# A change to a kernel

A Trainium2 kernel in raw Bass. Each change is traced through the code before it is run; then its result is given, and at the end why.

## The inputs

From the reference program:

~~~python
kernel_name = 'mk_prb_d4_jaxref_r8_4db829'
~~~

The reference program's inputs, by name, type and shape:

~~~text
L0_attn_x: float32 [4, 512, 256]
L0_attn_Wq: float32 [256, 256]
L0_attn_bq: float32 [256]
L0_attn_Wk: float32 [256, 256]
L0_attn_bk: float32 [256]
L0_attn_Wv: float32 [256, 256]
L0_attn_bv: float32 [256]
L0_attn_Wo: float32 [256, 256]
L0_attn_bo: float32 [256]
L0_ffn_w_gate_up: float32 [2048, 256]
L0_ffn_w_proj: float32 [256, 1024]
L1_attn_Wq: float32 [256, 256]
L1_attn_Wk: float32 [256, 256]
L1_attn_Wv: float32 [256, 256]
L1_attn_Wo: float32 [256, 256]
L1_attn_conv_w: float32 [256, 4]
L1_attn_conv_b: float32 [256]
L1_attn_Wig: float32 [256, 256]
L1_attn_b_ig: float32 [256]
L1_attn_Wog: float32 [256, 256]
L1_attn_b_og: float32 [256]
L1_attn_Wg: float32 [16, 256]
L1_attn_b_g: float32 [16]
L1_attn_gn_w: float32 [256]
L1_attn_gn_b: float32 [256]
L1_attn_mn_w: float32 [256]
L1_attn_mn_b: float32 [256]
L1_ffn_input_ids: int32 [4, 128]
L1_ffn_gate_w: float32 [16, 256]
L1_ffn_gate_b: float32 [16]
L1_ffn_W1: float32 [16, 176, 256]
L1_ffn_W3: float32 [16, 176, 256]
L1_ffn_W2: float32 [16, 256, 176]
L1_ffn_Ws1: float32 [176, 256]
L1_ffn_Ws3: float32 [176, 256]
L1_ffn_Ws2: float32 [256, 176]
L2_attn_wq: float32 [256, 256]
L2_attn_wk: float32 [256, 256]
L2_attn_wv: float32 [256, 256]
L2_attn_wo: float32 [256, 256]
L2_ffn_gate_cp: float32 [2033]
L2_ffn_up_cp: float32 [2033]
L2_ffn_down_cp: float32 [2033]
L3_attn_Wq: float32 [256, 256]
L3_attn_bq: float32 [256]
L3_attn_Wk: float32 [256, 256]
L3_attn_bk: float32 [256]
L3_attn_Wv: float32 [256, 256]
L3_attn_bv: float32 [256]
L3_attn_Wo: float32 [256, 256]
L3_attn_bo: float32 [256]
L3_ffn_router_w: float32 [8, 256]
L3_ffn_shared_gate: float32 [176, 256]
L3_ffn_shared_up: float32 [176, 256]
L3_ffn_shared_down: float32 [256, 176]
L3_ffn_w_gate: float32 [8, 176, 256]
L3_ffn_w_up: float32 [8, 176, 256]
L3_ffn_w_down: float32 [8, 256, 176]
~~~

## The kernel

This version passes the check below. Parts that the changes do not touch are left out, as marked.

~~~python
from contextlib import ExitStack
import numpy as np
import concourse.bass as bass
from concourse import mybir
from concourse.alu_op_type import AluOpType as ALU
ACT = mybir.ActivationFunctionType
AX = mybir.AxisListType
F32 = mybir.dt.float32
F32R = mybir.dt.float32r
BF16 = mybir.dt.bfloat16
I32 = mybir.dt.int32
U32 = mybir.dt.uint32
P = 128
BATCH, T, C = 4, 512, 256
KC = C // P
TT = T // P
NT = BATCH * TT
H, D = 16, 16
G = H // 4
STEPS = BATCH * G
STACK = 64
# ... lines 22 to 26 left out
HID = 4 * C
J = HID // P
I = 176
E1, CAP = 16, 128
SLOTS = E1 * CAP
E3 = 8
CH = E3 + E3 // 2
NEG = -1e30
class Count:
    def __init__(self, nc, ctx, name, by=1):
        self.sem, self.by, self.n, self.base = ctx.enter_context(nc.semaphore(name)), by, 0, 0
    def up(self):
        self.n += self.by
        return self.sem, self.by
    def now(self):
        return self.sem, self.n
    def at(self, events):
        return self.sem, self.base + events * self.by
class Banks:
# ... lines 46 to 52 left out
        at = {}
# ... lines 54 to 62 left out
    def tile(self, key):
        return self.psum[:, self.place[key][0], :]
# ... lines 65 to 67 left out
    def free(self, key):
        bank, turn = self.place[key]
        return self.emptied[bank], turn
    def fill(self, key):
        return self.filled[self.place[key][0]], 1
    def full(self, key):
        bank, turn = self.place[key]
        return self.filled[bank], turn
    def drain(self, key):
        return self.emptied[self.place[key][0]], 1
    def done(self, key):
        bank, turn = self.place[key]
# ... lines 80 to 85 stand in the diff
        out.append(item)
        if n % every == every - 1:
            out, side = out + side[:each], side[each:]
    return out + side
def carry_out(order, parts):
    for item in order:
        part = parts.get(item[0])
        if part is not None:
            part(*item[1:])
class Place:
    pass
# ... lines 97 to 101 left out
def turned(pe, out, blocks, ident):
    last = None
    for n, block in enumerate(blocks):
        last = pe.transpose(out[:, n * P:(n + 1) * P], block, ident)
    return last
class Kernel:
    def __init__(self, nc, ctx, d):
        self.nc, self.ctx, self.d = nc, ctx, d
# ... lines 110 to 117 stand in the diff
    def begin(self, order, rings):
        for c in self.counts.values():
            c.base = c.n
        self.banks.seat_all(order, rings)
EVENTS = ("dve_step", "act_step", "pool_step",
          "variance", "rstd", "normed", "high_cut", "low_cut", "gate_made", "tanh", "squared", "summed", "inverse_rms", "residual_added",
          "raw_made", "stacked", "k_extra_in", "rows_made", "weighed",
          "w16", "magnitude", "sign", "restored", "ternary_made",
# ... lines 126 to 132 stand in the diff
    out = w_out[:, :, :].rearrange("p (a b) c -> p a (b c)", b=2)
    return jobs + [(d["ffn0_out"][:, k, :], out[:, k, :]) for k in range(4)]
# ... lines 135 to 137 left out
def ternary_sync(k, st, jobs):
    sp, c = k.nc.sync, k.counts
    def ternary(n):
        if n >= DEPTH:
            sp.wait_ge(*c["w16"].at(n - DEPTH + 1))
        sp.dma_start(st.raw[n % DEPTH][:, :], jobs[n][0]).then_inc(*st.raw_in[n % DEPTH].up())
    carry_out(ternary_order(jobs), {"ternary": ternary})
def ternary_scalar(k, st, jobs):
    act, c = k.nc.scalar, k.counts
    def ternary(n):
# ... lines 148 to 151 left out
        act.copy(t.w16[:, :], st.raw[n % DEPTH][:, :]).then_inc(*c["w16"].up())
# ... lines 153 to 157 left out
    pe, c, banks = k.nc.tensor, k.counts, k.banks
    pe.wait_ge(*k.loads["constants_cast"].now())
    def ternary(n):
        key = ("ternary", n)
# ... lines 162 to 166 left out
    dve, c, banks = k.nc.vector, k.counts, k.banks
    def ternary(n):
        key, t = ("ternary", n), st.tern[n % DEPTH]
# ... lines 170 to 172 left out
        dve.scalar_tensor_tensor(t.mask[:, :], t.scale[:, :], 257.0 / 512, t.mag[:, :], ALU.mult, ALU.is_lt).then_inc(*c["dve_step"].up())
        dve.wait_ge(*c["dve_step"].now())
        dve.tensor_tensor(t.what[:, :], t.mask[:, :], t.scale[:, :], ALU.mult).then_inc(*c["dve_step"].up())
        dve.wait_ge(*c["dve_step"].now())
        dve.tensor_tensor(t.diff[:, :], t.what[:, :], t.mag[:, :], ALU.subtract).then_inc(*c["dve_step"].up())
# ... lines 178 to 191 left out
        sb = lambda *a: k.sb(ctx, *a)
        st = Place()
        ident, st.groups = sb("ident_loaded", [P, P]), sb("groups", [P, P], BF16)
        st.raw = [sb(f"tern_raw{i}", [P, 512]) for i in range(DEPTH)]
        st.raw_in = [k.load(f"tern_raw_in{i}") for i in range(DEPTH)]
        st.tern = []
# ... lines 198 to 209 left out
        nc.vector.tensor_copy(k.ident_r[:, :], ident[:, :]).then_inc(*c["dve_step"].up())
# ... lines 211 to 225 left out
def load_weights(k, n):
    loaded, at = k.load(f"weights{n}"), 0
    for name in weight_names(k.d, n):
        _, kc, m = k.d[name].shape
        k.w[name] = k.places[n % 2][:, at:at + kc * m].rearrange("p (k m) -> p k m", k=kc)
        at += kc * m
        k.nc.sync.dma_start(k.w[name], k.d[name]).then_inc(*loaded.up())
def stream_buffers(k, ctx):
    k.streams += 1
    sb = lambda name, *a: k.sb(ctx, f"{name}_{k.streams}", *a)
    st = Place()
    st.stats, st.moments, st.rstd = sb("stats", [P, TT, 6]), sb("moments", [P, TT, 2]), sb("rstd", [P, TT])
    st.xn, st.xnT, st.rowsT = sb("xn", [P, TT, C]), sb("xnT", [P, KC, T]), sb("rowsT", [P, KC, T])
    return st
def vector_stats(k, st, b):
    dve, c = k.nc.vector, k.counts
    for tt in range(TT):
        dve.bn_stats(st.stats[:, tt, :], k.x[:, b * TT + tt, :]).then_inc(*c["dve_step"].up())
    for tt in range(TT):
        dve.wait_ge(*c["dve_step"].now())
        dve.bn_aggr(st.moments[:, tt, :], st.stats[:, tt, :]).then_inc(*c["dve_step"].up())
    dve.wait_ge(*c["dve_step"].now())
    if b > 0:
        dve.wait_ge(*c["rstd"].at(b))
    dve.tensor_scalar(st.rstd[:, :], st.moments[:, :, 1], EPS, None, ALU.add).then_inc(*c["variance"].up())
def gpsimd_rstd(k, st, b):
    pool, c = k.nc.gpsimd, k.counts
    pool.wait_ge(*c["variance"].at(b + 1))
    pool.tensor_tensor(st.rstd[:, :], st.rstd[:, :], k.minus_half[:, 0:TT], ALU.pow).then_inc(*c["rstd"].up())
# ... lines 255 to 257 left out
    for tt in range(TT):
# ... lines 259 to 261 left out
    pe, banks = k.nc.tensor, k.banks
    turned(pe, banks.tile(key), [rows[:, tt, kc * P:(kc + 1) * P] for tt in range(TT)], k.ident).then_inc(*banks.fill(key))
def vector_add(k, x_turn, b, tt, key, psum, scale=None):
    dve, banks = k.nc.vector, k.banks
    xt = k.x[:, b * TT + tt, :]
    dve.wait_ge(*banks.full(key))
    if (b, tt) in x_turn:
# ... lines 269 to 273 left out
    x_turn[b, tt] = banks.done(key)
def attention_buffers(k, ctx, block):
    nc, c = k.nc, k.counts
    sb = lambda name, *a: k.sb(ctx, f"{name}_{block}", *a)
    st = Place()
    st.stats, st.moments, st.rstd = sb("stats", [P, TT, 6]), sb("moments", [P, TT, 2]), sb("rstd", [P, TT])
    st.xn, st.xnT, st.rowsT = sb("xn", [P, TT, C]), [sb(f"xnT{i}", [P, KC, T]) for i in range(2)], sb("rowsT", [P, KC, T])
    st.raw = sb("raw", [P, 2 * G, TT, 4 * D])
    st.stack = [sb(f"stack{i}", [P, 2 * K_ROWS + 3 * D]) for i in range(2)]
    st.qsT, st.ksT = ([sb(f"{n}sT{i}", [P, 2, T], F32R) for i in range(3)] for n in "qk")
    st.v = [sb(f"v{i}", [P, TT, H, 32]) for i in range(2)]
    st.max, st.inv_sum = sb("max", [P, 2, TT, 4]), sb("inv_sum", [P, H])
    st.probs = [sb(f"probs{i}", [P, 2, T]) for i in range(4)]
    st.acc_sb, st.heads_out = sb("acc_sb", [P, T]), sb("heads_out", [P, KC, TT, P])
    for engine, step, t, v in ((nc.vector, c["dve_step"], st.stack[0], st.v[0]), (nc.gpsimd, c["pool_step"], st.stack[1], st.v[1])):
# ... lines 289 to 314 left out
        at = (b + 1) * G
# ... lines 316 to 322 left out
    pe, c, banks = k.nc.tensor, k.counts, k.banks
    def turn_xn(b):
        key = ("turn_xn", b)
        pe.wait_ge(*banks.free(key))
        pe.wait_ge(*c["normed"].at((b + 1) * TT))
        for kc in range(KC):
# ... lines 329 to 331 left out
        key = ("proj", b, tt)
        pe.wait_ge(*banks.free(key))
        pe.wait_ge(*banks.done(("turn_xn", b)))
        tokens = [st.xnT[b % 2][:, kc, tt * P:(tt + 1) * P] for kc in range(KC)]
# ... lines 336 to 353 left out
        key = ("max", s, hp, qt)
# ... lines 355 to 367 left out
        key, q0 = ("score", s, kt, hp), kt * P if causal else 0
# ... lines 369 to 381 left out
        key, b, g, q0 = ("sum", s), s // G, s % G, kt * P if causal else 0
# ... lines 383 to 394 left out
        key = ("heads", s)
# ... lines 396 to 399 left out
        key = ("turn_heads", b)
        pe.wait_ge(*banks.free(key))
        pe.wait_ge(*banks.done(("heads", (b + 1) * G - 1)))
        for kc in range(KC):
# ... lines 404 to 406 left out
        key = ("out", b)
        pe.wait_ge(*banks.free(key))
        pe.wait_ge(*banks.done(("turn_heads", b)))
        for tt in range(TT):
# ... lines 411 to 415 left out
    act, c, banks = k.nc.scalar, k.counts, k.banks
    def turn_q(s):
        key = ("turn_q", s)
# ... lines 419 to 423 left out
        key = ("turn_k", s)
# ... lines 425 to 429 left out
        key = ("turn_max", s)
# ... lines 431 to 433 left out
        key, n, q0 = ("score", s, kt, hp), pair_no(s, kt, hp), kt * P if causal else 0
# ... lines 435 to 439 left out
        key = ("sum", s)
# ... lines 441 to 445 left out
        key = ("turn_heads", b)
# ... lines 447 to 452 left out
    dve, c, banks = k.nc.vector, k.counts, k.banks
# ... lines 454 to 460 left out
        key = ("proj", b, tt)
# ... lines 462 to 473 left out
        rows, b, g = st.stack[s % 2], s // G, s % G
        raw = st.raw[:, :, :, :].rearrange("p (s g) t e -> p s g (t e)", s=2)[:, :, g, :].rearrange("p s (n d) -> p s n d", d=D)
# ... lines 476 to 479 left out
        dve.tensor_copy(stacked(rows, 0, 0).bitcast(F32R), raw).then_inc(*c["dve_step"].up())
        dve.wait_ge(*c["dve_step"].now())
        dve.tensor_copy(stacked(rows, 2 * D, D).bitcast(F32R), raw).then_inc(*c["dve_step"].up())
        dve.tensor_tensor(stacked(rows, D, 2 * D).bitcast(F32R), raw, stacked(rows, 0, 0), ALU.subtract).then_inc(*c["stacked"].up())
    def max_(s, hp, qt):
        key, n = ("max", s, hp, qt), (qt + 1) * P
        top = st.max[:, s % 2, qt, 2 * hp:2 * hp + 2]
# ... lines 487 to 497 left out
        top = st.max[:, s % 2, :, :].rearrange("p t h -> p (t h)")
# ... lines 499 to 504 left out
        dve.tensor_scalar(cols[:, :, AUG + 2].bitcast(F32R), top, -1.0, None, ALU.mult).then_inc(*c["dve_step"].up())
# ... lines 506 to 508 left out
        key, b, g = ("heads", s), s // G, s % G
# ... lines 510 to 521 left out
        key, xt = ("out", b), k.x[:, b * TT:(b + 1) * TT, :]
# ... lines 523 to 527 left out
    pool, c, banks = k.nc.gpsimd, k.counts, k.banks
# ... lines 529 to 537 left out
    dve.tensor_scalar(bias[:, 0, :], bias[:, 0, :], 0.25, None, ALU.mult).then_inc(*c["dve_step"].up())
    dve.wait_ge(*loaded.now())
    dve.tensor_scalar(wqk[:, :, 0:C], wqk[:, :, 0:C], 0.25, None, ALU.mult).then_inc(*c["dve_step"].up())
# ... lines 541 to 544 left out
        at = b * G
# ... lines 546 to 557 left out
    sp, load, inbox = k.nc.sync, k.load("load0"), k.load("inbox_zeroed")
# ... lines 559 to 566 left out
    pe, c, banks = k.nc.tensor, k.counts, k.banks
# ... lines 568 to 573 left out
    def up(b, j):
        half(("up", b, j), b, HID + j * P)
    def mean_square(b):
        key = ("mean_square", b)
        pe.wait_ge(*banks.free(key))
        pe.wait_ge(*c["summed"].at((b + 1) * J))
        for tt in range(TT):
# ... lines 581 to 583 left out
        key = ("down", b, tt)
# ... lines 585 to 591 left out
    act, c, banks = k.nc.scalar, k.counts, k.banks
    act.wait_ge(*k.loads["inbox_zeroed"].now())
    def turn_xn(b):
        key = ("turn_xn", b)
# ... lines 596 to 601 left out
        key, n = ("gate", b, j), b * J + j
# ... lines 603 to 617 left out
    dve, c, banks = k.nc.vector, k.counts, k.banks
# ... lines 619 to 627 left out
    def up(b, j):
        key, h = ("up", b, j), st.h[(b * J + j) % 2][:, :]
        dve.wait_ge(*banks.full(key))
        dve.wait_ge(*banks.done(("gate", b, j)))
        dve.tensor_tensor(h, banks.tile(key), h, ALU.mult).then_inc(*banks.drain(key))
# ... lines 633 to 718 left out
    def up(b, j):
        half(("up", b, j), b, I + j * P, shared_rows(j))
# ... lines 721 to 728 left out
ROUTE = ("logits", "route_exp", "route_log", "route_score", "route_top", "route_weight", "count", "send")
# ... lines 730 to 1082 left out
    def up(b, j):
        key, h = ("up", b, j), st.hT[0:shared_rows(j), j, :]
        dve.wait_ge(*banks.full(key))
        dve.wait_ge(*banks.done(("gate", b, j)))
        dve.tensor_tensor(h, banks.tile(key)[0:shared_rows(j), :], h, ALU.mult).then_inc(*banks.drain(key))
# ... lines 1088 to 1093 left out
def block1_gpsimd(k, st, order, sent):
    pool, c, banks = k.nc.gpsimd, k.counts, k.banks
    def kv(b):
# ... lines 1097 to 1101 left out
        pool.tensor_tensor(st.inflow[:, :, :], st.qk[:, :, C:2 * C], st.v1[:, :, :], ALU.mult).then_inc(*c["kv"].up())
# ... lines 1103 to 1106 left out
    def send(b):
        pool.wait_ge(*c["slots_made"].at(b + 1))
        for tt in range(TT):
            for n in range(2):
# ... lines 1111 to 1117 stand in the diff
    for step in range(E1 + 3):
        out += [(stages[n], step - n) for n in (3, 2, 1, 0) if 0 <= step - n < E1]
# ... lines 1120 to 1146 stand in the diff
    def turn_hidden(e):
        key, h = ("turn_hidden", e), st.hidden[e % EXPERT_TURN]
        pe.wait_ge(*banks.free(key))
        pe.wait_ge(*banks.done(("unit", e)))
        pe.transpose(banks.tile(key)[:, 0:P], h[:, 0:P], k.ident)
        pe.transpose(banks.tile(key)[0:I - P, P:2 * P], h[:, P:I], k.ident).then_inc(*banks.fill(key))
    def expert_out(e):
        key, hT = ("expert_out", e), st.hT[e % EXPERT_TURN]
# ... lines 1155 to 1162 stand in the diff
        act.wait_ge(*banks.full(key))
        if e >= EXPERT_TURN:
            act.wait_ge(*banks.full(("unit", e - EXPERT_TURN)))
        act.copy(st.tokensT[e % EXPERT_TURN][:, :, :], banks.tile(key)[:, 0:C].rearrange("p (k t) -> p k t", k=KC)).then_inc(*banks.drain(key))
    def unit(e):
        key = ("unit", e)
        act.wait_ge(*banks.full(key))
        if e >= EXPERT_TURN:
            act.wait_ge(*banks.full(("turn_hidden", e - EXPERT_TURN)))
        act.activation(st.hidden[e % EXPERT_TURN][:, :], banks.tile(key)[:, 0:I], ACT.Silu).then_inc(*c["silu"].up())
# ... lines 1173 to 1181 stand in the diff
        dve.wait_ge(*c["silu"].at(e + 1))
        dve.tensor_tensor(h, banks.tile(key)[:, I:2 * I], h, ALU.mult).then_inc(*banks.drain(key))
    def turn_hidden(e):
        key, hT = ("turn_hidden", e), st.hT[e % EXPERT_TURN]
        dve.wait_ge(*banks.full(key))
        if e >= EXPERT_TURN:
# ... lines 1188 to 1194 stand in the diff
               ("gate_bias", [P, 2 * C], d["gate_bias"].partition_broadcast(P)), ("mn_w", [P, C], d["mn_w"].partition_broadcast(P)),
               ("mn_b", [P, C], d["mn_b"].partition_broadcast(P)), ("gn_w", [P, C], d["gn_w"].partition_broadcast(P)),
               ("gn_b", [P, C], d["gn_b"].partition_broadcast(P)), ("route_bias", [P, E1], d["route_bias"].partition_broadcast(P)),
               ("expert_iota", [P, E1], d["expert_iota"]), ("spare", [P, TT, 2], d["spare"]))
    tiles = {}
    for name, shape, source in sources:
        tiles[name] = k.sb(ctx, name, shape)
        nc.sync.dma_start(tiles[name][tuple([slice(None)] * len(shape))], source).then_inc(*load.up())
# ... lines 1203 to 1210 left out
    nc.sync.wait_ge(*load.now())
    nc.sync.wait_ge(*cast.now())
def route_buffers(k, ctx):
    sb, r = lambda *a: k.sb(ctx, *a), Place()
    r.logits, r.z, r.u, r.log, r.um1, r.scores, r.ranked = (sb(f"route_{n}", [P, TT * E1]) for n in ("logits", "z", "u", "log", "um1", "scores", "ranked"))
    r.top, r.top_at = sb("route_top", [P, TT, 8]), sb("route_top_at", [P, TT, 8], U32)
    r.expert, r.weight, r.position, r.fits = (sb(f"route_{n}", [P, TT, 2]) for n in ("expert", "weight", "position", "fits"))
# ... lines 1218 to 1233 stand in the diff
            block1_constants(k, st, ctx)
# ... lines 1235 to 1240 stand in the diff
            k.begin(order, BLOCK1_RINGS)
            x_turn = {}
            block1_tensor(k, st, order)
            block1_scalar(k, st, order)
            block1_vector(k, st, order, x_turn, sent)
# ... lines 1246 to 1349 stand in the diff
            main += [("scores", b, qt), ("turn_probs", b, qt)]
        main += [("context", b, mc) for mc in range(KC)] + [("out", b, tt) for tt in range(TT)]
        side = []
# ... lines 1353 to 1359 stand in the diff
BLOCK2_RINGS = {"turn_xn": SCORE, "proj": SCORE, "v": SCORE, "scores": PROB, "turn_probs": SCORE, "context": SCORE, "out": SCORE,
                "gate": GATE, "up": UP, "down": GATE}
def block2_tensor(k, st, order):
    pe, c, banks = k.nc.tensor, k.counts, k.banks
    wqk, wv, wo = (k.w[n] for n in ("wqk2", "wv2", "wo2"))
    def turn_xn(b, kc):
        key = ("turn_xn", b, kc)
        pe.wait_ge(*banks.free(key))
        pe.wait_ge(*c["normed"].at((b + 1) * TT))
        tensor_turn(k, st.xn, key, kc)
    def proj(b, part, mc):
        key, c0 = ("proj", b, part, mc), part * C + mc * P
# ... lines 1372 to 1374 left out
        products(pe, banks.tile(key), [(wqk[:, kc, c0:c0 + P], st.xnT[:, kc, :]) for kc in range(KC)]).then_inc(*banks.fill(key))
    def v(b, tt):
        key = ("v", b, tt)
        pe.wait_ge(*banks.free(key))
        products(pe, banks.tile(key)[:, 0:C], [(st.xnT[:, kc, tt * P:(tt + 1) * P], wv[:, kc, :]) for kc in range(KC)]).then_inc(*banks.fill(key))
    def scores(b, qt):
# ... lines 1381 to 1386 left out
    def turn_probs(b, qt):
# ... lines 1388 to 1390 left out
        turned(pe, banks.tile(key), [st.probs[:, qt, kt * P:(kt + 1) * P] for kt in range(TT)], k.ident).then_inc(*banks.fill(key))
# ... lines 1392 to 1412 left out
    def up(b, j):
        half(("up", b, j), b, HID + j * P)
# ... lines 1415 to 1422 left out
def block2_scalar(k, st, order):
    act, c, banks = k.nc.scalar, k.counts, k.banks
    def turn_xn(b, kc):
# ... lines 1426 to 1430 left out
        act.copy(st.xnT[:, kc, :], banks.tile(key)).then_inc(*banks.drain(key))
    def proj(b, part, mc):
# ... lines 1433 to 1436 left out
        act.copy((st.qT, st.kT)[part][:, mc, :], banks.tile(key)).then_inc(*banks.drain(key))
    def scores(b, qt):
# ... lines 1439 to 1442 left out
        act.activation(st.probs[:, qt, :], banks.tile(key), ACT.Exp, bias=st.top[:, qt:qt + 1], scale=1.0 / 16,
                       accum_out=st.total[:, qt:qt + 1]).then_inc(*banks.drain(key))
    def turn_probs(b, qt):
# ... lines 1446 to 1449 left out
        act.copy(st.probsT[:, :, qt * P:(qt + 1) * P], banks.tile(key).rearrange("p (k q) -> p k q", k=TT)).then_inc(*banks.drain(key))
    def context(b, mc):
# ... lines 1452 to 1455 left out
        act.copy(st.rowsT[:, mc, :], banks.tile(key)).then_inc(*banks.drain(key))
    def gate(b, j):
        key, n = ("gate", b, j), b * J + j
        act.wait_ge(*banks.full(key))
        if n >= 2:
            act.wait_ge(*c["hidden_low"].at(n - 1))
        act.activation(st.unit[:, j % 2, :], banks.tile(key), ACT.Tanh, scale=0.5).then_inc(*c["tanh"].up())
# ... lines 1463 to 1468 stand in the diff
                dve.wait_ge(*banks.full(("turn_xn", b - 1, kc)))
        vector_norm(k, st, b)
    def cut(b, kc):
        dve.wait_ge(*banks.done(("turn_xn", b, kc)))
        if b > 0:
            dve.wait_ge(*banks.full(("up", b - 1, J - 1)))
            dve.wait_ge(*c["low_cut"].at(b * KC))
        dve.tensor_copy(st.high[:, kc, :], st.xnT[:, kc, :]).then_inc(*c["high_cut"].up())
# ... lines 1477 to 1482 left out
    def scores(b, qt):
        key, top, total = ("scores", b, qt), st.top[:, qt:qt + 1], st.total[:, qt:qt + 1]
        dve.wait_ge(*banks.full(key))
        dve.tensor_reduce(top, banks.tile(key), AX.X, ALU.max).then_inc(*c["dve_step"].up())
        dve.wait_ge(*c["dve_step"].now())
        dve.tensor_scalar(top, top, -1.0 / 16, None, ALU.mult).then_inc(*c["top_found"].up())
    def turn_probs(b, qt):
        probs, total = st.probs[:, qt, :], st.total[:, qt:qt + 1]
        dve.wait_ge(*banks.done(("scores", b, qt)))
        dve.reciprocal(total, total).then_inc(*c["dve_step"].up())
        dve.wait_ge(*c["dve_step"].now())
        dve.tensor_scalar(probs, probs, total, None, ALU.mult).then_inc(*c["weighted"].up())
    def out(b, tt):
        vector_add(k, x_turn, b, tt, ("out", b, tt), banks.tile(("out", b, tt))[:, 0:C])
    def gate(b, j):
        key, h = ("gate", b, j), st.unit[:, j % 2, :]
        dve.wait_ge(*c["tanh"].at(b * J + j + 1))
        dve.scalar_tensor_tensor(h, h, 1.0, banks.tile(key), ALU.add, ALU.mult).then_inc(*banks.drain(key))
    def up(b, j):
        key, h = ("up", b, j), st.unit[:, j % 2, :]
        dve.wait_ge(*banks.full(key))
        dve.wait_ge(*banks.done(("gate", b, j)))
        dve.tensor_tensor(h, banks.tile(key), h, ALU.mult).then_inc(*banks.drain(key))
        dve.wait_ge(*banks.done(key))
        if b > 0:
            dve.wait_ge(*banks.full(("down", b - 1, TT - 1)))
# ... lines 1509 to 1518 stand in the diff
            pool.wait_ge(*banks.full(("up", b - 1, J - 1)))
        pool.tensor_tensor(st.low[:, kc, :], st.xnT[:, kc, :], st.high[:, kc, :].bitcast(F32), ALU.subtract).then_inc(*c["low_cut"].up())
    def up(b, j):
        pool.wait_ge(*c["hidden_high"].at(b * J + j + 1))
# ... lines 1523 to 1569 stand in the diff
    for b in range(BATCH):
        at = b * G
        first, step = (at - G + 1.40, 0.15) if b > 0 else (-2.9, 0.05)
# ... lines 1573 to 1577 left out
        for n, (name, _, j) in enumerate(units):
            first = at + (0.42 + 0.21 * n if n < 4 else 1.23 + 0.21 * (n - 4))
# ... lines 1580 to 1584 left out
def block3_sync(k, st, order):
    sp, c, banks = k.nc.sync, k.counts, k.banks
    def comb(b):
        sp.wait_ge(*banks.done(("comb", b)))
# ... lines 1589 to 1813 left out
def build(nc, d, out):
    with ExitStack() as ctx:
# ... lines 1816 to 1824 left out
        k.inbox = nc.dram_tensor("inbox", (SLOTS + 2 * BATCH * T, C), F32).ap()
        k.outbox = nc.dram_tensor("outbox", (SLOTS, C), F32).ap()
        k.comb = [nc.dram_tensor(f"comb{b}", (E3, T), BF16).ap() for b in range(BATCH)]
        k.slots, k.slot_weights = sb("slots", [P, BATCH * 2 * TT], I32), sb("slot_weights", [P, BATCH * 2 * TT])
        with ExitStack() as weights:
            k.w_in, k.w_out = k.sb(weights, "ffn0_in", [P, KC, 2 * HID], F32R), k.sb(weights, "ffn0_out", [P, J, C], F32R)
            setup(k)
            block0(k)
# ... lines 1833 to 1840 stand in the diff
        nc.sync.wait_ge(*stored.now())
def chunked(a):
    return np.ascontiguousarray(a.reshape(-1, P, a.shape[-1]).transpose(1, 0, 2))
def constants():
    i = np.arange(P)
    ident = np.eye(P, dtype=np.float32)
# ... lines 1847 to 1852 left out
    high = (bits & np.uint32(0xFFFFF000)).view(np.float32)
# ... lines 1854 to 1860 left out
    q, powers, crossed = spline_tables()
# ... lines 1862 to 1868 left out
def spline_places():
    points, n = 2033, HID * C
    t = np.linspace(0.0, points - 1.0, n, dtype=np.float64)
    i = np.clip(np.floor(t).astype(np.int64), 0, points - 2)
    first = i[::P]
    return points, t, i.reshape(-1, P), first
def spline_tables():
    points, t, i, first = spline_places()
# ... lines 1877 to 1967 left out
~~~

## The check

Each version is built for the chip and then run in the instruction-level simulator with its race detector on. The run must end, and the outputs must be finite and agree with the reference within bounds. A version can fail by a data race, a semaphore race, a deadlock, NaN or inf, wrong values, a read of memory that it has not written, or a refusal by the build. The simulator fills memory that was never written with NaN and refuses most reads of bytes that still belong to an earlier tile.

## Change 1, to the kernel above

~~~diff
--- before.py
+++ after.py
@@ -80,6 +80,7 @@
         return self.emptied[bank], turn + 1
 PROB, SCORE, GATE, UP = (0, 1), (2, 3, 4), (7,), (5,)
 SCORES, WORK, SUMS, SINGLE = (0,), (2, 4), (6,), (7,)
+SPLINE_BANKS = (5, 7)
 def blend(main, side, every, each=1):
     out, side = [], list(side)
     for n, item in enumerate(main):
@@ -110,8 +111,8 @@
         self.banks = Banks(nc, ctx, ctx.enter_context(nc.psum_tensor("bank", [P, 8, 512], F32)))
         self.counts = {name: Count(nc, ctx, name) for name in EVENTS}
         self.loads, self.streams = {}, 0
-    def sb(self, ctx, name, shape, dt=F32):
-        return ctx.enter_context(self.nc.sbuf_tensor(name, shape, dt))
+    def sb(self, ctx, name, shape, dt=F32, side=None):
+        return ctx.enter_context(self.nc.sbuf_tensor(name, shape, dt, side=side))
     def load(self, name):
         self.loads[name] = Count(self.nc, self.ctx, name, 16)
         return self.loads[name]
@@ -126,7 +127,7 @@
           "convolved", "conv_made", "queried", "kv", "gates_made", "norm_squared", "norm_summed", "norm_rooted", "inflow_made",
           "centred", "group_squared", "group_summed", "group_rooted", "group_scaled", "group_weighted", "gated",
           "route_exp", "route_plus", "route_log", "softplus", "route_scores", "load_made", "slots_made", "silu",
-          "cubics", "spline_split", "combined", "top_found", "weighted", "hidden_high", "hidden_low",
+          "cubics", "cubic_high", "spline_split", "combined", "top_found", "weighted", "hidden_high", "hidden_low",
           "x16", "sine", "cosine", "rotated", "comb_made", "hidden16")
 def ternary_jobs(d, w_in, w_out):
     jobs = [(d["ffn0_in"][:, k, c:c + 512], w_in[:, k, c:c + 512]) for k in range(KC) for c in range(0, 2 * HID, 512)]
@@ -1111,7 +1112,79 @@
                 pool.indirect_dma_start(k.inbox[:, :], bass.IndirectOffsetOnAxis(ap=st.route.slots[:, tt, n:n + 1], axis=0),
                                         st.xn[:, tt, :], None).then_inc(*sent.up())
     carry_out(order, {"stats": lambda b: gpsimd_rstd(k, st, b), "kv": kv, "group_scale": group_scale, "send": send})
-EXPERT_TURN = 8
+RUNS, SPLINE_W, SPLINE_K = 2 * HID, 512, 16
+SPLINE_INNER = (KC, KC, J)
+def spline_order():
+    out = [("points", 0), ("points", 1)]
+    for n in range(3):
+        out += [("run", n, c0, part) for c0 in range(0, RUNS, SPLINE_W) for part in range(2)] + [("split", n)]
+        if n == 0:
+            out.append(("points", 2))
+    return out
+def blend_after(first, main, n, every):
+    return first[:n] + blend(main, first[n:], every)
+def joined(*parts):
+    return {name: part for some in parts for name, part in some.items()}
+SPLINE_RINGS = {"run": SPLINE_BANKS}
+def spline_tensor(k, st):
+    pe, c, banks = k.nc.tensor, k.counts, k.banks
+    def run(n, c0, part):
+        key, r0 = ("run", n, c0, part), 64 * (n % 2) + 32 * part
+        if (n, c0, part) == (0, 0, 0):
+            pe.wait_ge(*st.loaded.now())
+        pe.wait_ge(*banks.free(key))
+        pe.wait_ge(*c["cubics"].at(n + 1))
+        pe.matmul(banks.tile(key), st.powers[r0:r0 + SPLINE_K, :], st.points[r0:r0 + SPLINE_K, c0:c0 + SPLINE_W],
+                  start=True, stop=True).then_inc(*banks.fill(key))
+    return {"run": run}
+def spline_target(st, n, c0):
+    inner = SPLINE_INNER[n]
+    dest = st.raw[:, :].rearrange("p (c o) -> p c o", c=inner).rearrange("p c o -> p o c")
+    return dest[:, c0 // inner:(c0 + SPLINE_W) // inner, :], lambda ap: ap.rearrange("p (o c) -> p o c", c=inner)
+def spline_halves(ffn2, n):
+    w_in, w_out = ffn2
+    return ([w[:, :, 0:HID] for w in w_in], [w[:, :, HID:2 * HID] for w in w_in], [w[:, :, :] for w in w_out])[n]
+def spline_grid(st, n):
+    return st.raw[:, :].rearrange("p (c o) -> p c o", c=SPLINE_INNER[n])
+def spline_scalar(k, st, ffn2):
+    act, c, banks = k.nc.scalar, k.counts, k.banks
+    def run(n, c0, part):
+        key = ("run", n, c0, part)
+        if part == 0:
+            target, grid = spline_target(st, n, c0)
+            act.wait_ge(*banks.full(key))
+            if n > 0:
+                act.wait_ge(*c["spline_split"].at(n))
+            act.copy(target, grid(banks.tile(key))).then_inc(*banks.drain(key))
+    def split(n):
+        for c0 in range(0, RUNS, SPLINE_W):
+            act.wait_ge(*banks.done(("run", n, c0, 1)))
+        act.copy(spline_halves(ffn2, n)[0], spline_grid(st, n)).then_inc(*c["cubic_high"].up())
+    return {"run": run, "split": split}
+def spline_vector(k, st):
+    dve, c, banks = k.nc.vector, k.counts, k.banks
+    def points(n):
+        rows = slice(64 * (n % 2), 64 * (n % 2) + 48)
+        if n == 0:
+            dve.wait_ge(*st.q_in.now())
+        dve.wait_ge(*st.points_in.at(2 if n < 2 else 3))
+        dve.tensor_tensor(st.points[rows, :], st.points[rows, :], st.q[rows, :], ALU.mult).then_inc(*c["cubics"].up())
+    def run(n, c0, part):
+        key = ("run", n, c0, part)
+        if part == 1:
+            target, grid = spline_target(st, n, c0)
+            dve.wait_ge(*banks.full(key))
+            dve.wait_ge(*banks.done(("run", n, c0, 0)))
+            dve.copy_predicated(target, grid(st.crossed[:, c0:c0 + SPLINE_W]), grid(banks.tile(key))).then_inc(*banks.drain(key))
+    return {"points": points, "run": run}
+def spline_gpsimd(k, st, ffn2):
+    pool, c = k.nc.gpsimd, k.counts
+    def split(n):
+        high, low = spline_halves(ffn2, n)
+        pool.wait_ge(*c["cubic_high"].at(n + 1))
+        pool.tensor_tensor(low, spline_grid(st, n), high.bitcast(F32), ALU.subtract).then_inc(*c["spline_split"].up())
+    return {"split": split}
+EXPERT_TURN, EXPERT_RESULTS = 3, 4
 def experts_order():
     stages = ("turn_tokens", "unit", "turn_hidden", "expert_out")
     out = []
@@ -1120,27 +1193,42 @@
     return out
 EXPERTS_RINGS = {"turn_tokens": SCORE, "unit": PROB, "turn_hidden": SCORE, "expert_out": PROB}
 EXPERT_LOADS = 4
+EXPERTS_AT_ONCE = E1 // EXPERT_LOADS
 def experts_sync(k, st, order, sent, out):
-    sp, banks = k.nc.sync, k.banks
+    sp, c, banks, d = k.nc.sync, k.counts, k.banks, k.d
     sp.wait_ge(*sent.now())
-    per = E1 // EXPERT_LOADS
-    for n, load in enumerate(st.tokens_in):
-        sp.dma_start(st.tokens[:, n * per:(n + 1) * per, :], k.inbox[n * per * CAP:(n + 1) * per * CAP, :].rearrange("(e p) c -> p e c", p=P)).then_inc(*load.up())
+    def tokens(n):
+        part = k.inbox[n * EXPERTS_AT_ONCE * CAP:(n + 1) * EXPERTS_AT_ONCE * CAP, :]
+        if n >= 2:
+            sp.wait_ge(*banks.full(("turn_tokens", (n - 1) * EXPERTS_AT_ONCE - 1)))
+        sp.dma_start(st.tokens[n % 2][:, :, :], part.rearrange("(e p) c -> p e c", p=P)).then_inc(*st.tokens_in[n % 2].up())
+    def points(n):
+        if n == 2:
+            sp.wait_ge(*banks.full(("run", 0, RUNS - SPLINE_W, 1)))
+            sp.wait_ge(*banks.full(("run", 0, RUNS - SPLINE_W, 0)))
+            sp.dma_start(st.points[0:48, :], d["points2"]).then_inc(*st.points_in.up())
     def expert_out(e):
         sp.wait_ge(*banks.done(("expert_out", e)))
-        sp.dma_start(k.outbox[e * CAP:(e + 1) * CAP, :], st.result[:, e, :]).then_inc(*out.up())
-    carry_out(order, {"expert_out": expert_out})
-    sp.wait_ge(*out.now())
-def experts_tensor(k, st, order):
+        sp.dma_start(k.outbox[e * CAP:(e + 1) * CAP, :], st.result[:, e % EXPERT_RESULTS, :]).then_inc(*out[e % EXPERT_RESULTS].up())
+        if e % EXPERTS_AT_ONCE == 0 and e // EXPERTS_AT_ONCE + 2 < EXPERT_LOADS:
+            tokens(e // EXPERTS_AT_ONCE + 2)
+    tokens(0)
+    tokens(1)
+    carry_out(order, {"expert_out": expert_out, "points": points})
+    for o in out:
+        sp.wait_ge(*o.now())
+def experts_tensor(k, st):
     pe, c, banks = k.nc.tensor, k.counts, k.banks
-    pe.wait_ge(*k.loads["experts1_loaded"].now())
     def turn_tokens(e):
         key = ("turn_tokens", e)
         pe.wait_ge(*banks.free(key))
-        pe.wait_ge(*st.tokens_in[e * EXPERT_LOADS // E1].now())
-        turned(pe, banks.tile(key), [st.tokens[:, e, kc * P:(kc + 1) * P] for kc in range(KC)], k.ident).then_inc(*banks.fill(key))
+        load = e // EXPERTS_AT_ONCE
+        pe.wait_ge(*st.tokens_in[load % 2].at(load // 2 + 1))
+        turned(pe, banks.tile(key), [st.tokens[load % 2][:, e % EXPERTS_AT_ONCE, kc * P:(kc + 1) * P] for kc in range(KC)], k.ident).then_inc(*banks.fill(key))
     def unit(e):
         key = ("unit", e)
+        if e == 0:
+            pe.wait_ge(*k.loads["experts1_loaded"].now())
         pe.wait_ge(*banks.free(key))
         pe.wait_ge(*banks.done(("turn_tokens", e)))
         products(pe, banks.tile(key)[:, 0:2 * I], [(st.tokensT[e % EXPERT_TURN][:, kc, :], st.w_in[:, e * KC + kc, :]) for kc in range(KC)]).then_inc(*banks.fill(key))
@@ -1155,8 +1243,8 @@
         pe.wait_ge(*banks.free(key))
         pe.wait_ge(*banks.done(("turn_hidden", e)))
         products(pe, banks.tile(key)[:, 0:C], [(hT[0:shared_rows(j), j, :], st.w_out[0:shared_rows(j), e * 2 + j, :]) for j in range(2)]).then_inc(*banks.fill(key))
-    carry_out(order, {"turn_tokens": turn_tokens, "unit": unit, "turn_hidden": turn_hidden, "expert_out": expert_out})
-def experts_scalar(k, st, order):
+    return {"turn_tokens": turn_tokens, "unit": unit, "turn_hidden": turn_hidden, "expert_out": expert_out}
+def experts_scalar(k, st, out):
     act, c, banks = k.nc.scalar, k.counts, k.banks
     def turn_tokens(e):
         key = ("turn_tokens", e)
@@ -1173,9 +1261,11 @@
     def expert_out(e):
         key = ("expert_out", e)
         act.wait_ge(*banks.full(key))
-        act.copy(st.result[:, e, :], banks.tile(key)[:, 0:C]).then_inc(*banks.drain(key))
-    carry_out(order, {"turn_tokens": turn_tokens, "unit": unit, "expert_out": expert_out})
-def experts_vector(k, st, order):
+        if e >= EXPERT_RESULTS:
+            act.wait_ge(*out[e % EXPERT_RESULTS].at(e // EXPERT_RESULTS))
+        act.copy(st.result[:, e % EXPERT_RESULTS, :], banks.tile(key)[:, 0:C]).then_inc(*banks.drain(key))
+    return {"turn_tokens": turn_tokens, "unit": unit, "expert_out": expert_out}
+def experts_vector(k, st):
     dve, c, banks = k.nc.vector, k.counts, k.banks
     def unit(e):
         key, h = ("unit", e), st.hidden[e % EXPERT_TURN][:, :]
@@ -1188,7 +1278,7 @@
             dve.wait_ge(*banks.full(("expert_out", e - EXPERT_TURN)))
         dve.tensor_copy(hT[:, 0, :], banks.tile(key)[:, 0:P])
         dve.tensor_copy(hT[0:I - P, 1, :], banks.tile(key)[0:I - P, P:2 * P]).then_inc(*banks.drain(key))
-    carry_out(order, {"unit": unit, "turn_hidden": turn_hidden})
+    return {"unit": unit, "turn_hidden": turn_hidden}
 def block1_constants(k, st, ctx):
     nc, d, load = k.nc, k.d, k.load("load1")
     sources = (("conv_w", [P, KC, 4], d["conv_w"]), ("conv_b", [P, KC], d["conv_b"]), ("gamma_bias", [P, KC], d["gamma_bias"]),
@@ -1218,16 +1308,18 @@
     r.slots, r.total = sb("route_slots", [P, TT, 2], I32), sb("route_total", [P, TT])
     r.onehot, r.prod, r.load = sb("route_onehot", [P, TT, 2, E1]), sb("route_prod", [P, TT, 2, E1]), sb("route_load", [P, TT, E1], BF16)
     return r
-def block1(k):
+def block1(k, late):
     nc, d, c = k.nc, k.d, k.counts
     with ExitStack() as outer:
         w_in, w_out = k.sb(outer, "experts1_in", [P, E1 * KC, 2 * I]), k.sb(outer, "experts1_out", [P, E1 * 2, C])
         sent = k.load("sent")
+        points, points_in = k.sb(outer, "points", [112, RUNS]), k.load("points_in")
         with ExitStack() as ctx:
             sb = lambda *a: k.sb(ctx, *a)
             st = stream_buffers(k, ctx)
-            st.inflow, st.normed, st.v1, st.squares = (sb(f"{n}1", [P, TT, C]) for n in ("inflow", "normed", "v", "squares"))
+            st.inflow, st.normed, st.v1 = (sb(f"{n}1", [P, TT, C]) for n in ("inflow", "normed", "v"))
             st.qk, st.qk_squares, st.gates = sb("qk1", [P, TT, 2 * C]), sb("qk_squares", [P, TT, 2 * C]), sb("gates1", [P, TT, 2 * C])
+            st.squares = st.qk_squares[:, :, :].rearrange("p t c -> p (t c)")[:, 0:TT * C].rearrange("p (t c) -> p t c", c=C)
             st.conv, st.gamma, st.memT = sb("conv", [P, KC, T]), sb("gamma", [P, KC, T]), sb("memT", [P, KC, T])
             st.norms, st.group_mean, st.group_var = sb("norms", [P, TT, 2 * H]), sb("group_mean", [P, TT * H]), sb("group_var", [P, TT * H])
             st.hT, st.route = sb("hT1", [P, 2, T]), route_buffers(k, ctx)
@@ -1235,6 +1327,8 @@
             nc.sync.wait_ge(*k.loads["inbox_zeroed"].now())
             loaded = k.load("experts1_loaded")
             nc.all_engine_barrier()
+            for n in range(2):
+                nc.sync.dma_start(points[64 * n:64 * n + 48, :], d[f"points{n}"]).then_inc(*points_in.up())
             nc.sync.dma_start(w_in[:, :, :], d["experts1_in"]).then_inc(*loaded.up())
             nc.sync.dma_start(w_out[:, :, :], d["experts1_out"]).then_inc(*loaded.up())
             order = block1_order()
@@ -1246,104 +1340,35 @@
             block1_gpsimd(k, st, order, sent)
             nc.sync.wait_ge(*sent.now())
             nc.all_engine_barrier()
+        k.ffn2 = [[k.sb(late, f"ffn2_{n}_{part}", shape, F32R, "right") for part in ("high", "low")]
+                  for n, shape in (("in", [P, KC, 2 * HID]), ("out", [P, J, C]))]
         with ExitStack() as ctx:
             sb = lambda *a: k.sb(ctx, *a)
             st = Place()
             st.w_in, st.w_out = w_in, w_out
-            st.tokens, st.result = sb("expert_tokens", [P, E1, C]), sb("expert_result", [P, E1, C])
+            st.tokens, st.result = [sb(f"expert_tokens{i}", [P, EXPERTS_AT_ONCE, C]) for i in range(2)], sb("expert_result", [P, EXPERT_RESULTS, C])
             st.tokensT, st.hT = ([sb(f"expert_{n}T{i}", [P, 2, P]) for i in range(EXPERT_TURN)] for n in "xh")
             st.hidden = [sb(f"expert_h{i}", [P, I]) for i in range(EXPERT_TURN)]
-            st.tokens_in = [k.load(f"expert_tokens_in{i}") for i in range(EXPERT_LOADS)]
-            order = experts_order()
-            k.begin(order, EXPERTS_RINGS)
-            experts_sync(k, st, order, sent, k.load("expert_stored"))
-            experts_tensor(k, st, order)
-            experts_scalar(k, st, order)
-            experts_vector(k, st, order)
+            st.tokens_in = [k.load(f"expert_tokens_in{i}") for i in range(2)]
+            st.points, st.points_in, st.raw = points, points_in, sb("spline_raw", [P, RUNS])
+            st.powers, st.loaded, st.q_in = sb("powers", [112, P]), k.load("spline_loaded"), k.load("spline_q_in")
+            st.q, st.crossed = k.places[1][:, 0:RUNS], k.places[1][:, RUNS:2 * RUNS].bitcast(I32)
+            for n in range(2):
+                nc.sync.dma_start(st.q[64 * n:64 * n + 48, :], d["spline_q"]).then_inc(*st.q_in.up())
+            nc.sync.dma_start(st.powers[0:48, :], d["spline_powers"]).then_inc(*st.loaded.up())
+            nc.sync.dma_start(st.powers[64:112, :], d["spline_powers"]).then_inc(*st.loaded.up())
+            nc.sync.dma_start(st.crossed, d["spline_crossed"]).then_inc(*st.loaded.up())
+            order = blend_after(spline_order(), experts_order(), 4, 2)
+            out = [k.load(f"expert_stored{i}") for i in range(EXPERT_RESULTS)]
+            k.begin(order, EXPERTS_RINGS | SPLINE_RINGS)
+            experts_sync(k, st, order, sent, out)
+            carry_out(order, experts_tensor(k, st) | spline_tensor(k, st))
+            carry_out(order, joined(experts_scalar(k, st, out), spline_scalar(k, st, k.ffn2)))
+            carry_out(order, joined(experts_vector(k, st), spline_vector(k, st)))
+            carry_out(order, spline_gpsimd(k, st, k.ffn2))
             nc.all_engine_barrier()
-RUNS, SPLINE_W, SPLINE_K = 2 * HID, 512, 16
-SPLINE_INNER = (KC, KC, J)
-def spline_order():
-    out, combined = [("points", 0)], [("combine", t, n) for n in range(2) for t in range(NT)]
-    for n in range(3):
-        if n + 1 < 3:
-            out.append(("points", n + 1))
-        runs = [("run", n, c0, part) for c0 in range(0, RUNS, SPLINE_W) for part in range(2)]
-        out += (blend(runs, combined, 1, 4) if n == 2 else runs) + [("split", n)]
-    return out
-SPLINE_RINGS = {"run": PROB}
-def run_no(n, c0, part):
-    return (n * RUNS + c0) // SPLINE_W * 2 + part
-def spline_sync(k, st, order):
-    sp, c, d = k.nc.sync, k.counts, k.d
-    for t, n in ((st.powers, "spline_powers"), (st.crossed, "spline_crossed"), (st.q, "spline_q")):
-        sp.dma_start(t[:, :], d[n]).then_inc(*st.loaded.up())
-    def points(n):
-        if n == 2:
-            sp.wait_ge(*k.banks.full(("run", 0, RUNS - SPLINE_W, 1)))
-        sp.dma_start(st.points[n % 2][:, :], d[f"points{n}"]).then_inc(*st.points_in[n % 2].up())
-        if n == 1:
-            load_weights(k, 3)
-    carry_out(order, {"points": points})
-def spline_tensor(k, st, order):
-    pe, c, banks = k.nc.tensor, k.counts, k.banks
-    def run(n, c0, part):
-        key, r0 = ("run", n, c0, part), 32 * part
-        pe.wait_ge(*banks.free(key))
-        pe.wait_ge(*c["cubics"].at(n + 1))
-        pe.matmul(banks.tile(key), st.powers[r0:r0 + SPLINE_K, :], st.points[n % 2][r0:r0 + SPLINE_K, c0:c0 + SPLINE_W],
-                  start=True, stop=True).then_inc(*banks.fill(key))
-    carry_out(order, {"run": run})
-def spline_target(st, n, c0):
-    inner = SPLINE_INNER[n]
-    dest = st.raw[n % 2][:, :].rearrange("p (c o) -> p c o", c=inner).rearrange("p c o -> p o c")
-    return dest[:, c0 // inner:(c0 + SPLINE_W) // inner, :], lambda ap: ap.rearrange("p (o c) -> p o c", c=inner)
-def spline_scalar(k, st, order):
-    act, c, banks = k.nc.scalar, k.counts, k.banks
-    def run(n, c0, part):
-        key = ("run", n, c0, part)
-        if part == 0:
-            target, grid = spline_target(st, n, c0)
-            act.wait_ge(*banks.full(key))
-            if n == 2:
-                act.wait_ge(*c["spline_split"].at(1))
-            act.copy(target, grid(banks.tile(key))).then_inc(*banks.drain(key))
-    carry_out(order, {"run": run})
-def spline_vector(k, st, order):
-    dve, c, banks = k.nc.vector, k.counts, k.banks
-    dve.wait_ge(*st.loaded.now())
-    def points(n):
-        dve.wait_ge(*st.points_in[n % 2].at(n // 2 + 1))
-        dve.tensor_tensor(st.points[n % 2][:, :], st.points[n % 2][:, :], st.q[:, :], ALU.mult).then_inc(*c["cubics"].up())
-    def run(n, c0, part):
-        key = ("run", n, c0, part)
-        if part == 1:
-            target, grid = spline_target(st, n, c0)
-            dve.wait_ge(*banks.full(key))
-            dve.wait_ge(*banks.done(("run", n, c0, 0)))
-            dve.copy_predicated(target, grid(st.crossed[:, c0:c0 + SPLINE_W]), grid(banks.tile(key))).then_inc(*banks.drain(key))
-    def combine(t, n):
-        at = 2 * t + n
-        if t == 0:
-            dve.wait_ge(*st.fetched.now())
-            if n == 1:
-                dve.wait_ge(*c["combined"].now())
-        dve.scalar_tensor_tensor(k.x[:, t, :], st.rows[:, at, :], k.slot_weights[:, at:at + 1], k.x[:, t, :], ALU.mult, ALU.add).then_inc(*c["combined"].up())
-    def split(n):
-        raw = st.raw[n % 2][:, :].rearrange("p (c o) -> p c o", c=SPLINE_INNER[n])
-        high, low = ((w[:, :, 0:HID] for w in st.w_in), (w[:, :, HID:2 * HID] for w in st.w_in), (w[:, :, :] for w in st.w_out))[n]
-        dve.wait_ge(*banks.done(("run", n, RUNS - SPLINE_W, 1)))
-        dve.wait_ge(*banks.done(("run", n, RUNS - 2 * SPLINE_W, 1)))
-        dve.tensor_copy(high, raw).then_inc(*c["dve_step"].up())
-        dve.wait_ge(*c["dve_step"].now())
-        dve.tensor_tensor(low, raw, high.bitcast(F32), ALU.subtract).then_inc(*c["spline_split"].up())
-    carry_out(order, {"points": points, "run": run, "combine": combine, "split": split})
-def spline_gpsimd(k, st):
-    for n in range(NT * 2):
-        k.nc.gpsimd.indirect_dma_start(st.rows[:, n, :], None, k.outbox[:, :],
-                                       bass.IndirectOffsetOnAxis(ap=k.slots[:, n:n + 1], axis=0)).then_inc(*st.fetched.up())
 def block2_order():
-    out = [("stats", 0), ("norm", 0)] + [("turn_xn", 0, kc) for kc in range(KC)] + [("cut", 0, kc) for kc in range(KC)]
+    out = [("fetch", 0), ("combine", 0), ("stats", 0), ("norm", 0)] + [("turn_xn", 0, kc) for kc in range(KC)] + [("cut", 0, kc) for kc in range(KC)]
     for b in range(BATCH):
         main = [("proj", b, part, mc) for part in range(2) for mc in range(KC)] + [("v", b, tt) for tt in range(TT)]
         for qt in range(TT):
@@ -1353,7 +1378,8 @@
         for j in range(J):
             side += [("gate", b, j), ("up", b, j)]
         if b + 1 < BATCH:
-            side += [("stats", b + 1), ("norm", b + 1)] + [("turn_xn", b + 1, kc) for kc in range(KC)] + [("cut", b + 1, kc) for kc in range(KC)]
+            main = [("fetch", b + 1)] + main
+            side += [("combine", b + 1), ("stats", b + 1), ("norm", b + 1)] + [("turn_xn", b + 1, kc) for kc in range(KC)] + [("cut", b + 1, kc) for kc in range(KC)]
         side += [("down", b, tt) for tt in range(TT)]
         out += blend(main, side, 1)
     return out
@@ -1463,6 +1489,15 @@
     carry_out(order, {"turn_xn": turn_xn, "proj": proj, "scores": scores, "turn_probs": turn_probs, "context": context, "gate": gate})
 def block2_vector(k, st, order, x_turn):
     dve, c, banks = k.nc.vector, k.counts, k.banks
+    def combine(b):
+        dve.wait_ge(*st.fetched[b % 2].at(b // 2 * 2 * TT + 2 * TT))
+        for n in range(2):
+            if n == 1:
+                dve.wait_ge(*c["combined"].now())
+            for tt in range(TT):
+                at, xt = 2 * (b * TT + tt) + n, k.x[:, b * TT + tt, :]
+                dve.scalar_tensor_tensor(xt, st.rows[b % 2][:, 2 * tt + n, :], k.slot_weights[:, at:at + 1], xt, ALU.mult, ALU.add).then_inc(*c["combined"].up())
+        dve.wait_ge(*c["combined"].now())
     def norm(b):
         if b > 0:
             for kc in range(KC):
@@ -1509,10 +1544,17 @@
         dve.tensor_copy(st.h_high[:, j, :], h).then_inc(*c["hidden_high"].up())
     def down(b, tt):
         vector_add(k, x_turn, b, tt, ("down", b, tt), banks.tile(("down", b, tt))[:, 0:C], 0.5)
-    carry_out(order, {"stats": lambda b: vector_stats(k, st, b), "norm": norm, "cut": cut, "v": v, "scores": scores, "turn_probs": turn_probs, "out": out,
+    carry_out(order, {"combine": combine, "stats": lambda b: vector_stats(k, st, b), "norm": norm, "cut": cut, "v": v, "scores": scores, "turn_probs": turn_probs, "out": out,
                       "gate": gate, "up": up, "down": down})
 def block2_gpsimd(k, st, order):
     pool, c, banks = k.nc.gpsimd, k.counts, k.banks
+    def fetch(b):
+        if b >= 2:
+            pool.wait_ge(*c["combined"].at((b - 1) * 2 * TT))
+        for n in range(2 * TT):
+            at = b * 2 * TT + n
+            pool.indirect_dma_start(st.rows[b % 2][:, n, :], None, k.outbox[:, :],
+                                    bass.IndirectOffsetOnAxis(ap=k.slots[:, at:at + 1], axis=0)).then_inc(*st.fetched[b % 2].up())
     def cut(b, kc):
         pool.wait_ge(*c["high_cut"].at(b * KC + kc + 1))
         if b > 0:
@@ -1523,47 +1565,29 @@
         if b > 0:
             pool.wait_ge(*banks.full(("down", b - 1, TT - 1)))
         pool.tensor_tensor(st.h_low[:, j, :], st.unit[:, j % 2, :], st.h_high[:, j, :].bitcast(F32), ALU.subtract).then_inc(*c["hidden_low"].up())
-    carry_out(order, {"stats": lambda b: gpsimd_rstd(k, st, b), "cut": cut, "up": up})
+    carry_out(order, {"fetch": fetch, "stats": lambda b: gpsimd_rstd(k, st, b), "cut": cut, "up": up})
 def block2(k):
     nc = k.nc
-    with ExitStack() as weights:
-        w_in, w_out = ([k.sb(weights, f"ffn2_{n}_{part}", shape, F32R) for part in ("high", "low")]
-                       for n, shape in (("in", [P, KC, 2 * HID]), ("out", [P, J, C])))
-        with ExitStack() as ctx:
-            sb = lambda *a: k.sb(ctx, *a)
-            st = Place()
-            st.w_in, st.w_out = w_in, w_out
-            st.rows, st.fetched = sb("expert_rows", [P, NT * 2, C]), k.load("fetched")
-            st.powers, st.crossed, st.q = sb("powers", [48, P]), sb("crossed", [P, RUNS], I32), sb("spline_q", [48, RUNS])
-            st.loaded, st.points_in = k.load("spline_loaded"), [k.load(f"points_in{i}") for i in range(2)]
-            st.points, st.raw = [sb(f"points{i}", [48, RUNS]) for i in range(2)], [sb(f"spline_raw{i}", [P, RUNS]) for i in range(2)]
-            order = spline_order()
-            k.begin(order, SPLINE_RINGS)
-            spline_gpsimd(k, st)
-            spline_sync(k, st, order)
-            spline_tensor(k, st, order)
-            spline_scalar(k, st, order)
-            spline_vector(k, st, order)
-            nc.sync.wait_ge(*k.loads["weights2"].now())
-            nc.all_engine_barrier()
-        with ExitStack() as ctx:
-            sb = lambda *a: k.sb(ctx, *a)
-            st = stream_buffers(k, ctx)
-            st.w_in, st.w_out = w_in, w_out
-            st.qT, st.kT, st.v = sb("qT2", [P, KC, T]), sb("kT2", [P, KC, T]), sb("v2", [P, TT, C])
-            st.probs, st.probsT = sb("probs2", [P, TT, T]), sb("probsT", [P, TT, T])
-            st.top, st.total = sb("top2", [P, TT]), sb("total2", [P, TT])
-            st.high, st.low = sb("xnT_high2", [P, KC, T], F32R), sb("xnT_low2", [P, KC, T], F32R)
-            st.unit = sb("unit2", [P, 2, T])
-            st.h_high, st.h_low = (sb(f"h2_{n}", [P, J, T], F32R) for n in ("high", "low"))
-            order = block2_order()
-            k.begin(order, BLOCK2_RINGS)
-            x_turn = {}
-            block2_tensor(k, st, order)
-            block2_scalar(k, st, order)
-            block2_vector(k, st, order, x_turn)
-            block2_gpsimd(k, st, order)
-            nc.all_engine_barrier()
+    with ExitStack() as ctx:
+        sb = lambda *a: k.sb(ctx, *a)
+        st = stream_buffers(k, ctx)
+        st.w_in, st.w_out = k.ffn2
+        st.rows, st.fetched = [sb(f"expert_rows{i}", [P, 2 * TT, C]) for i in range(2)], [k.load(f"fetched{i}") for i in range(2)]
+        st.qT, st.kT, st.v = sb("qT2", [P, KC, T]), sb("kT2", [P, KC, T]), sb("v2", [P, TT, C])
+        st.probs, st.probsT = sb("probs2", [P, TT, T]), sb("probsT", [P, TT, T])
+        st.top, st.total = sb("top2", [P, TT]), sb("total2", [P, TT])
+        st.high, st.low = sb("xnT_high2", [P, KC, T], F32R), sb("xnT_low2", [P, KC, T], F32R)
+        st.unit = sb("unit2", [P, 2, T])
+        st.h_high, st.h_low = (sb(f"h2_{n}", [P, J, T], F32R) for n in ("high", "low"))
+        load_weights(k, 3)
+        order = block2_order()
+        k.begin(order, BLOCK2_RINGS)
+        x_turn = {}
+        block2_tensor(k, st, order)
+        block2_scalar(k, st, order)
+        block2_vector(k, st, order, x_turn)
+        block2_gpsimd(k, st, order)
+        nc.all_engine_barrier()
 def block3_order():
     timed = [(-3.0, ("stats", 0)), (-2.99, ("norm", 0)), (-2.98, ("turn_xn", 0)), (-2.97, ("residual", 0))]
     timed += [(-2.6, ("stats", 1)), (-2.5, ("norm", 1)), (-2.0, ("turn_xn", 1)), (-1.9, ("residual", 1))] + attention_timed()
@@ -1833,8 +1857,9 @@
         k.places.append(sb("weights_1", [P, max(size(1), size(3))]))
         load_weights(k, 1)
         load_weights(k, 2)
-        block1(k)
-        block2(k)
+        with ExitStack() as late:
+            block1(k, late)
+            block2(k)
         block3(k)
         stored = k.load("stored")
         nc.sync.dma_start(out.rearrange("b (t p) c -> p (b t) c", p=P), k.x[:, :, :]).then_inc(*stored.up())
~~~

### Trace

**Step 1. Inventory, in diff order.**
- `SPLINE_BANKS = (5, 7)`: new PSUM ring.
- `sb` gains `side`, passed to `sbuf_tensor`.
- `cubic_high` is a new event.
- New spline order and bodies run beside the experts, with one `raw` and one 112-partition `points`.
- `EXPERT_TURN` goes 8 to 3. `result` has 4 slots with four `out` semaphores, and `tokens` is two buffers of 4 experts.
- The `experts1_loaded` wait moves into `unit(0)`.
- `block1`: `points` in the outer scope, `squares` becomes a view of `qk_squares`, `ffn2` goes on the right side, and `q`/`crossed` sit in `k.places[1]`.
- The old spline phase is removed, with its sync waits and barrier.
- `block2`: `fetch` and `combine` per batch, two `rows` buffers, and `load_weights(k, 3)` at its start.
- `build`: `late` stack around both blocks.

**Step 2. Blended order.** `RUNS` = 2048, so each n has 8 runs. The spline list has 24 runs, 3 splits and 3 points = 30 items. Four lead, and the other 26 go one after every two of the 64 expert items, so all are placed. `("points", 2)` is side index 7, after expert item 16.

**Step 3. PSUM.** Can spline and expert banks meet? The experts use `PROB` (0, 1) and `SCORE` (2, 3, 4); the spline uses 5 and 7. Runs alternate parts, eight per n, so part 0 is bank 5 (ACT drains) and part 1 is bank 7 (DVE drains). Row tiles at 0, 32, 64 and 96 differ, and the Trainium skill's PSUM page warns of two row tiles in one bank. `pe.wait_ge(*banks.free(key))` keeps a bank's successive matmuls apart.

**Step 4. Points, q, powers.** Two DMAs fill rows 0:48 and 64:112. For n = 0 and 1 DVE waits `points_in.at(2)` = 32, the total of both. Rows 48:64 are never read: the matmul slices are 0:16, 32:48, 64:80 and 96:112. `q` has the same two ranges, and `q_in.now()` = 32 covers both. `powers` and `crossed` total 48 on `loaded`; PE waits for it before the first run, and DVE reads `crossed` only after a bank fill that follows. For n = 2, SP waits both last fills of n = 0 before overwriting rows 0:48, then DVE waits 48. PE needs `cubics.at(3)`. Ordered.

**Step 5. `raw` and the split.** ACT writes part 0, and DVE waits `done` of it before `copy_predicated`. ACT's `split` waits `done(("run", n, c0, 1))` for all four c0 values. Pool waits `cubic_high.at(n + 1)` and subtracts. ACT's first write of n = 1 waits `spline_split.at(1)`, and n = 2 waits for 2. That also covers ACT's own read of `raw`, since Pool waited for it. Shapes: [P, 2, 1024] for n = 0 and 1, [P, 8, 256] for n = 2. Everything is in SBUF, so Pool's operands are legal.

**Step 6. Tokens and results.** `tokens(2)` follows `expert_out(0)` and waits the fill of `turn_tokens` 3; `tokens(3)` follows `expert_out(4)` and waits for 7. Can SP block there while others need it? `expert_out(0)` is item 6 and `turn_tokens(3)` item 9; the other pair is 22 and 25. `("points", 2)` lies after item 16, in neither gap. PE waits `tokens_in[0].at(2)` = 32 for expert 8; the first load had already been waited for before the second was issued. `expert_out(4)` on ACT waits `out[0].at(1)` = 16, whose DMA SP issued before its tokens wait; expert 12 waits 48. Neither a cycle nor a mixed count appears.

**Step 7. Three turns.** `tokensT` slot 0 for e = 3 waits the fill of `unit` 0; `hidden` waits `turn_hidden` 0; `hT` waits `expert_out` 0. In the order each precedes its reuse. The moved `experts1_loaded` wait precedes the first read of `w_in`, and `w_out` is read later by the same PE.

**Step 8. Fetch and combine.** Batch b adds 8 DMAs to `fetched[b % 2]`: b = 0 waits 128, b = 2 waits 256, b = 3 waits 256 on the other. `fetch(2)` waits `combined.at(8)`, the end of batch 0; `fetch(3)` waits 16. In `combine`, the second pass waits for the first before re-reading `xt`. `fetch(b + 1)` opens batch b, needing only `combine(b - 1)`. All outbox stores are waited for before the barrier.

**Step 9. Waits lost with the removed block.** The old spline phase ended with `nc.sync.wait_ge(*k.loads["weights2"].now())` and then the barrier. `build` issues `load_weights(k, 2)` on the sync queue into `k.places[0]`, raising only that load's semaphore. Does any line of the new code wait for it? The new `block2` goes from allocations to `load_weights(k, 3)`, `k.begin` and the engine bodies. The preamble of `block2_tensor` takes `wqk, wv, wo` and defines functions without a wait. `turn_xn` waits a bank and `normed`. `v` reads `wv[:, kc, :]` after a bank wait only. `proj` reads `wqk` after three hidden lines, which have to hold its bank wait and its waits on `xnT`. The body of `block1` as printed waits `inbox_zeroed`, `sent` and the expert stores, none of them `weights2`. The diff adds no such wait.

**Step 10. Could something else order it?** The sync queue does wait for later loads, such as `experts1_loaded`'s effects through PE. The DMA page says completion is not FIFO per issuing engine; only the DMA's own full semaphore shows that its data has landed. So later loads prove nothing about `weights2`. A barrier orders what the engines have waited for; this code puts explicit load waits in front of barriers (`sent.now()` for instance). A wait could stand in omitted lines 1203 to 1210, but the removed line would then have been redundant. On the printed lines, PE's read of `wqk2` is unordered with the DMA writes.

**Step 11. Places[1] and weights 3.** `q` and `crossed` are last read by DVE before the experts' barrier; `load_weights(k, 3)` comes after it. Ordered.

**Step 12. Remaining places.** `squares` now shares bytes with `qk_squares`; its users are in omitted lines, so overlap between batches cannot be judged. The expert phase holds 77,824 (expert weights) + 8,192 (points) + 49,152 (`ffn2`) + 29,248 (locals, about) + 16,384 (`x`), about 180,800 bytes, plus places of unprinted size; the total cannot be formed. The right-side `ffn2` outlives the left stack without interleaving with it.

**Step 13. Weighing.** The spline, token, result and fetch handshakes close. The lost `weights2` wait has no printed replacement and does not depend on timing: a race detector would find block 2's first projection reading DMA-written weights with no ordering. The `squares` alias could give a race of the same class earlier; the space total is the lesser risk. The forecast is a data race.

Verdict before the run: it fails with a data race (chance of passing: 23 in 100).

### Result

The version passed the check. It also gave the right result on a Trainium2 chip.

## Why change 1 passed

A near version failed with a data race:

~~~text
RaceCondition: Single-core race (core 0)
READ(powers) without proper synchronization with prior op WRITE(powers) that updates spline_loaded to 16, but this READ only waited on spline_loaded >= 0. The prior op is SDMA packets on HWDGE queue of SP (qSPDynamicHW) engines 0,1,2,3,4,5,6,7,8,9,10,11,12,13,14,15 (#57 on engine 0).
Prior Instruction I-8813 :  SP DMACopy out=[dt.float32@powers_set:[[128, 48], [1, 128]]] in=[dt.float32@in_spline_powers_set:[[128, 48], [1, 128]]] queue=qSPDynamicHW mode=Copy oob_is_err=True cce_op=AluOpType.bypass single_packet=False ant_dge_precooked=True  update:S[spline_loaded]+=16
[cut]
~~~

From that version to this one:

~~~diff
--- before.py
+++ after.py
@@ -1131,4 +1131,6 @@
     def run(n, c0, part):
         key, r0 = ("run", n, c0, part), 64 * (n % 2) + 32 * part
+        if (n, c0, part) == (0, 0, 0):
+            pe.wait_ge(*st.loaded.now())
         pe.wait_ge(*banks.free(key))
         pe.wait_ge(*c["cubics"].at(n + 1))
@@ -1172,6 +1174,4 @@
         if part == 1:
             target, grid = spline_target(st, n, c0)
-            if (n, c0) == (0, 0):
-                dve.wait_ge(*st.loaded.now())
             dve.wait_ge(*banks.full(key))
             dve.wait_ge(*banks.done(("run", n, c0, 0)))
~~~

The easiest places to break it are the new loads without a barrier after them. `powers` is the one the near run exposes. There, the only `st.loaded.now()` wait stood on DVE at `part == 1`. PE reads `powers` earlier, after only `banks.free(key)` and `cubics`. `cubics` covers `q_in` and `points_in`, whose DMAs are issued before the `powers` ones, so it says nothing about `powers`. The message agrees: the read "only waited on spline_loaded >= 0". The part of it shown names no reading instruction; likely it is the first matmul. Now PE waits for all three DMAs, 48, before that matmul, and DVE reaches `crossed` through `banks.full(key)`, filled by PE after that wait.

The removed `weights2` wait has a likely substitute. `load_weights(k, 2)` is issued on SP before `experts1_in` and `experts1_out`, and PE waits for `experts1_loaded` in `unit(0)`, well before block 2. The DMA page says an increment lands only after every earlier write from that SDMA engine, and a tile of 128 partitions uses all 16. The full count therefore also covers the earlier weight writes. That rule comes from the skill page. Which edge the checker used is not shown.

The trace in hindsight. Step 10 went wrong: "So later loads prove nothing about `weights2`." It took "not FIFO per issuing engine" as a blanket rule. The page's counterexample is a later DMA on one engine behind an earlier one on 16. It also says the increment is strongly ordered behind all earlier writes of its own SDMA engine. The printed code shows `load_weights(k, 2)` before `block1`, then the `experts1_in` DMA into `w_in`, a tile of 128 partitions, on the same queue, and PE waiting for the full `experts1_loaded` count. Step 9 listed the waits of `block1` but left this one, in `experts_tensor`, out of the comparison, and step 13 then called the race independent of timing. Step 4 did find the wait that matters for `powers`, with the right total of 48. The space figures and semaphore counts of steps 6, 8 and 12 recount correctly. The `squares` alias of step 12 gave no race in this run.

To carry over. When a change removes a wait on a DMA load, check whether the reader waits for the full count of a later DMA on the same queue that uses all 16 SDMA engines before calling it a race; and when a load is shared, put its wait before the first engine that reads any of it, since a wait on an earlier-issued load does not cover it.
